# A change to a kernel

A Trainium2 kernel in Tile for eight cores. Each change is traced through the code before it is run; then its result is given, and at the end why.

## The inputs

From the reference program:

~~~python
kernel_name = 'mk_cond_resid_d2_seqx_r2_6880ef'
~~~

The reference program's inputs, by name, type and shape, before any split over the cores:

~~~text
x: bfloat16 [2, 2048, 512]
cond_1024: bfloat16 [2, 512]
L0_cond_W1: bfloat16 [512, 512]
L0_cond_b1: bfloat16 [512]
L0_cond_W2: bfloat16 [512, 512]
L0_cond_b2: bfloat16 [512]
L1_cond_W_z: bfloat16 [512, 512]
L1_cond_U_z: bfloat16 [512, 512]
L1_cond_C_z: bfloat16 [512, 512]
L1_cond_b_z: bfloat16 [512]
L1_cond_W_r: bfloat16 [512, 512]
L1_cond_U_r: bfloat16 [512, 512]
L1_cond_C_r: bfloat16 [512, 512]
L1_cond_b_r: bfloat16 [512]
L1_cond_W: bfloat16 [512, 512]
L1_cond_U: bfloat16 [512, 512]
L1_cond_C: bfloat16 [512, 512]
L1_cond_b: bfloat16 [512]
~~~

## The kernel

This version passes the check below.

~~~python
from concourse import mybir, bass
from concourse.libnrt import PhysicalAddress, get_dma_mask_from_physical, logical_to_physical_core_id
from concourse.masks import make_identity
AF = mybir.ActivationFunctionType
ALU = mybir.AluOpType
F32 = mybir.dt.float32
F16 = mybir.dt.float16
B16 = mybir.dt.bfloat16
GROUPS = [list(range(8))]
NSWEEP = 8
L = 4
TOL = 2.0**-6
def input_shard_spec():
    return {}
def _to_rank0(arm):
    rank = arm.logical % 8
    dst = logical_to_physical_core_id(arm.logical - rank, arm.node_id_4)
    mask = get_dma_mask_from_physical(arm.pa.phys, dst)
    return rank, PhysicalAddress.from_phys(dst, node_id=arm.node_id_4), mask
def kernel(tc, ins, outs):
    nc = tc.nc
    out = outs[0]
    pid = nc.partition_id()
    with tc.sbuf_pool(name="const", bufs=1) as cp, tc.sbuf_pool(name="work", bufs=3) as wp, tc.psum_pool(
        name="ps", bufs=1
    ) as pp:
        def bank(i, shape, dt=F32):
            return pp.tile(shape, dt, name=f"bank{i}", tag=f"b{i}")
        E_ = mybir.EngineType
        cond = cp.tile([2, 512], B16, name="cond")
        braw = cp.tile([8, 128], B16, name="braw")
        braw2 = cp.tile([12, 128], B16, name="braw2")
        w1 = cp.tile([128, 4, 512], B16, name="w1")
        w2 = cp.tile([128, 4, 512], B16, name="w2")
        xs = cp.tile([128, 4, 512], B16, name="xs")
        bias_names = ["L0_cond_b1", "L0_cond_b2", "L1_cond_b_r", "L1_cond_b", "L1_cond_b_z"]
        W, U, CC, P, vme, v2 = {}, {}, {}, {}, {}, {}
        suffix = {"r": "_r", "h": "", "z": "_z"}
        for g in ("z", "h", "r"):
            W[g] = cp.tile([128, 4, 512], B16, name=f"W{g}")
            CC[g] = cp.tile([128, 4, 512], B16, name=f"C{g}")
            U[g] = cp.tile([128, 4, 512], B16, name=f"U{g}")
            P[g] = cp.tile([128, 4, 2, 4, 64], B16, name=f"P{g}")
        idx = (pid % 2) * 4 + pid // 2
        xv = ins["x"].rearrange("b (q p j) f -> (b q) p (j f)", q=4, p=128)
        with tc.manual_schedule(engines={E_.SP}):
            def bias(i):
                dst = braw[4 * i : 4 * i + 4, :] if i < 2 else braw2[4 * i - 8 : 4 * i - 4, :]
                nc.sync.dma_start(out=dst, in_=ins[bias_names[i]].rearrange("(m p) -> m p", p=128))
            def mat(t, nm, lo=0, hi=4):
                nc.sync.dma_start(out=t[:, lo:hi, :], in_=ins[nm].rearrange("(o p) i -> p o i", p=128)[:, lo:hi, :])
            mat(w1, "L0_cond_W1", 0, 2)
            nc.sync.dma_start(out=cond[:], in_=ins["cond_1024"][:, :])
            bias(0)
            mat(w1, "L0_cond_W1", 2, 4)
            bias(1)
            mat(w2, "L0_cond_W2")
            nc.sync.dma_start(out=xs[:].rearrange("p j f -> p (j f)"), in_=xv[bass.ds(idx, 1), :, :].rearrange("a p f -> (a p) f"))
            mat(W["z"], "L1_cond_W_z")
            for i in (4, 3, 2):
                bias(i)
            for t, g, nm in ((CC, "z", "C_z"), (W, "h", "W"), (CC, "h", "C"), (W, "r", "W_r"), (CC, "r", "C_r"), (U, "r", "U_r"), (U, "z", "U_z"), (U, "h", "U")):
                mat(t[g], f"L1_cond_{nm}")
        warm = cp.tile([128, 1], F32, name="warm")
        ident = cp.tile([128, 128], B16, name="ident")
        AxT = cp.tile([128, 2, 4, 66], F16, name="AxT")
        BxT = cp.tile([128, 2, 4, 66], F16, name="BxT")
        Ax = [AxT[:, s] for s in range(2)]
        Bx = [BxT[:, s] for s in range(2)]
        carr = [cp.tile([128, 10, 4], F16, name=f"carr{k}") for k in range(NSWEEP - 1)]
        csend = [cp.tile([128, 4], F16, name=f"csend{k}") for k in range(NSWEEP - 1)]
        bsel = pid % 2
        ops = []
        def at(t, fn, *args):
            ops.append((t, len(ops), fn, args))
        def emit_ops():
            with tc.manual_schedule(engines={E_.PE, E_.Activation, E_.DVE, E_.Pool}):
                for _, _, fn, args in sorted(ops, key=lambda o: o[:2]):
                    fn(*args)
            ops.clear()
        def small(nm, dt=F32, shape=(128, 4, 2)):
            return cp.tile(list(shape), dt, name=nm)
        cT, bT = small("cT", B16), small("bT", F32, (128, 5, 4))
        hpre, hsg, h1 = small("hpre"), small("hsg"), small("h1", B16)
        gpre, gate2, gme = small("gpre"), small("gate2"), small("gme", F32, (128, 4))
        nvz = small("nvz", F32, (128, 4))
        w1T = cp.tile([128, 4, 512], B16, name="w1T")
        w2T = cp.tile([128, 4, 512], B16, name="w2T")
        pst = {}
        def start_dmas():
            make_identity(nc, ident[:])
            nc.gpsimd.memset(AxT[:], 0.0)
            nc.gpsimd.memset(BxT[:], 0.0)
            for t in carr:
                nc.gpsimd.memset(t[:, 0:2, :], 0.0)
            nc.vector.memset(warm[:], 0.0)
            nc.scalar.activation(warm[:], warm[:], AF.Sigmoid)
        def pe_warm(n, bi=7):
            p_ = bank(bi, [128, 128])
            for i in range(n):
                nc.tensor.matmul(p_[:], ident[:], ident[:], start=True, stop=True)
        def pe_cond():
            ps = pst["cond"] = bank(6, [128, 512], B16)
            for k in range(4):
                nc.tensor.transpose(ps[:, 2 * k : 2 * k + 2], cond[:, k * 128 : (k + 1) * 128], ident[:2, :2])
        def pe_bias(late):
            src = braw2 if late else braw
            n = 12 if late else 8
            if late:
                pst["cond"] = bank(6, [128, 512], B16)
            nc.tensor.transpose(pst["cond"][:, 8 : 8 + n], src[:], ident[:n, :n])
        def dve_cond():
            nc.vector.tensor_copy(cT[:].rearrange("p a b -> p (a b)"), pst["cond"][:, 0:8])
        def dve_bias(late):
            dst = bT[:, 2:5, :] if late else bT[:, 0:2, :]
            n = 12 if late else 8
            nc.vector.tensor_copy(dst.rearrange("p a b -> p (a b)"), pst["cond"][:, 8 : 8 + n])
        def pe_tr(w, o, bi):
            p_ = pst["tr"] = bank(bi, [128, 512], B16)
            for i in range(4):
                nc.tensor.transpose(p_[:, i * 128 : (i + 1) * 128], w[:, o, i * 128 : (i + 1) * 128], ident[:])
        def ev_tr(wt_, o):
            dst = wt_[:, :, o * 128 : (o + 1) * 128]
            src = pst["tr"][:].rearrange("p (i c) -> p i c", i=4)
            if o % 2:
                nc.scalar.copy(dst, src)
            else:
                nc.vector.tensor_copy(dst, src)
        def small_mm(wt_, rhs, key, bi, ms=range(4)):
            if 0 in ms:
                pst[key] = bank(bi, [128, 8])
            p_ = pst[key]
            for m in ms:
                for k in range(4):
                    nc.tensor.matmul(p_[:, 2 * m : 2 * m + 2], wt_[:, k, m * 128 : (m + 1) * 128], rhs[:, k, :], start=(k == 0), stop=(k == 3))
        def biased(o, key, row):
            nc.vector.tensor_tensor(o[:], pst[key][:].rearrange("p (m b) -> p m b", b=2), bT[:, row, :].unsqueeze(2).to_broadcast([128, 4, 2]), op=ALU.add)
        def gate_h():
            biased(hpre, "h", 0)
            nc.scalar.activation(hsg[:], hpre[:], AF.Sigmoid)
            nc.vector.tensor_mul(h1[:], hsg[:], hpre[:])
        def gate_g():
            biased(gpre, "g", 1)
            nc.scalar.activation(gate2[:], gpre[:], AF.Sigmoid)
            nc.vector.tensor_scalar_add(gate2[:], gate2[:], 2.0)
            nc.vector.tensor_copy(gme[:].unsqueeze(2), gate2[:, :, bass.ds(bsel, 1)])
        x1t = cp.tile([128, 4, 512], F32, name="x1t")
        gbc = cp.tile([128, 512], F32, name="gbc")
        identf = cp.tile([128, 128], F32, name="identf")
        x1b = cp.tile([128, 4, 512], B16, name="x1b")
        def pe_x(m):
            p_ = pst["x", m] = bank((4, 5, 0, 1)[m], [128, 512], B16)
            for j in range(4):
                nc.tensor.transpose(p_[:, j * 128 : (j + 1) * 128], xs[:, j, m * 128 : (m + 1) * 128], ident[:])
        def ev_x1b(m):
            if m % 2:
                nc.scalar.activation(x1b[:, m, :], pst["x", m][:], AF.Copy, scale=gme[:, m : m + 1])
            else:
                nc.vector.tensor_scalar(x1b[:, m, :], pst["x", m][:], gme[:, m : m + 1], None, op0=ALU.mult)
        def pe_gbc():
            p_ = pst["gbc"] = bank(6, [128, 512])
            for m in range(4):
                nc.tensor.transpose(p_[:, m * 128 : (m + 1) * 128], gme[:, m : m + 1].to_broadcast([128, 128]), identf[:])
        def act_gbc():
            nc.scalar.copy(gbc[:], pst["gbc"][:])
        def pool_x1t(j, h):
            sl = slice(h * 256, (h + 1) * 256)
            nc.gpsimd.tensor_mul(x1t[:, j, sl], xs[:, j, sl], gbc[:, sl])
        izc = cp.tile([128, 4, 512], F16, name="izc")
        ihh = cp.tile([128, 4, 512], F16, name="ihh")
        def v_of(g):
            v2[g], vme[g] = small(f"v2{g}"), small(f"vme{g}", F32, (128, 4))
            biased(v2[g], g, {"r": 2, "h": 3, "z": 4}[g])
            nc.vector.tensor_copy(vme[g][:].unsqueeze(2), v2[g][:, :, bass.ds(bsel, 1)])
            if g == "z":
                nc.vector.tensor_scalar_mul(nvz[:], vme[g][:], -1.0)
        def pe_p(g, m, bi):
            p_ = pst[g, m] = bank(bi, [128, 512])
            for k in range(4):
                nc.tensor.matmul(p_[:], W[g][:, k, m * 128 : (m + 1) * 128], x1b[:, k, :], start=(k == 0), stop=(k == 3))
        def ev_p(g, m, vec):
            dst = P[g][:, :, :, m, :]
            src = pst[g, m][:].rearrange("p (j s c) -> p j s c", j=4, s=2)
            if vec:
                nc.vector.tensor_scalar(dst, src, vme[g][:, m : m + 1], None, op0=ALU.add)
            else:
                nc.scalar.activation(dst, src, AF.Identity, bias=vme[g][:, m : m + 1])
        def act_iz(m):
            nc.scalar.activation(izc[:, m, :], pst["z", m][:], AF.Sigmoid, scale=-1.0, bias=nvz[:, m : m + 1])
        def act_ih(m):
            nc.scalar.activation(ihh[:, m, :], pst["h", m][:], AF.Tanh, bias=vme["h"][:, m : m + 1])
        def pool_ia(m):
            a2 = wp.tile([128, 2, 128], F16, name="ia")
            zv = izc[:, m, :].rearrange("p (a e t) -> p a e t", a=2, e=2)
            nc.gpsimd.tensor_mul(a2[:], zv[:, :, 0, :], zv[:, :, 1, :])
            nc.gpsimd.tensor_mul(
                AxT[:, :, m, 2:66],
                a2[:, 0].rearrange("p (s c) -> p s c", s=2),
                a2[:, 1].rearrange("p (s c) -> p s c", s=2),
            )
        iq = [cp.tile([128, 512], F16, name=f"iq{m}") for m in range(4)]
        def init_uq(ms):
            u_ = {m: wp.tile([128, 512], F16, name="iu") for m in ms}
            for m in ms:
                nc.vector.tensor_mul(u_[m][:], izc[:, m, :], ihh[:, m, :])
            for m in ms:
                nc.vector.tensor_sub(iq[m][:], ihh[:, m, :], u_[m][:])
        def dve_rec(ms):
            t1, q_ = {}, iq
            prev = {m: iq[m][:, 0:128] for m in ms}
            for j in range(1, 4):
                for m in ms:
                    t1[m] = wp.tile([128, 128], F16, name="it")
                    nc.vector.tensor_mul(t1[m][:], izc[:, m, j * 128 : (j + 1) * 128], prev[m])
                for m in ms:
                    if j < 3:
                        t2 = wp.tile([128, 128], F16, name="iv")
                        nc.vector.tensor_add(t2[:], t1[m][:], q_[m][:, j * 128 : (j + 1) * 128])
                        prev[m] = t2[:]
                    else:
                        nc.vector.tensor_add(
                            BxT[:, :, m, 2:66],
                            t1[m][:].rearrange("p (s c) -> p s c", s=2),
                            q_[m][:, j * 128 :].rearrange("p (s c) -> p s c", s=2),
                        )
        S = [[cp.tile([128, 266], F16, name=f"S{s}{i}") for i in range(2)] for s in range(2)]
        def starts(s, i):
            return S[s][i][:, 0:264].rearrange("p (m c) -> p m c", m=4)[:, :, 2:66]
        def ends(s, i):
            return S[s][i][:, 2:266].rearrange("p (m c) -> p m c", m=4)[:, :, 64:65]
        every = cp.tile([128, 8, 4, 512], B16, name="every")
        cnt = cp.tile([128, 4], F16, name="cnt")
        chk = cp.tile([128, 8, 4], F16, name="chk")
        ones = cp.tile([128, 1], F16, name="ones")
        flag = cp.tile([1, 1], mybir.dt.int32, name="flag")
        hfin = izc[:].rearrange("p j (m t) -> p j m t", m=4)
        identh = cp.tile([128, 128], F16, name="identh")
        yt = w2T
        NCAR = len(carr)
        carry_inc = {}
        with tc.collective(
            replica_groups=GROUPS, shared_outs=[t[:, 2:10, :] for t in carr], sems=NCAR
        ) as cc:
            def send_carry(sw, nxt):
                if sw < NCAR:
                    nc.gpsimd.tensor_copy(csend[sw][:].unsqueeze(2), ends(1, nxt))
                    inc = cc.remote_dma_broadcast_einops(carr[sw][:, 2:10, :], csend[sw][:], remote_sem=cc.sems[sw], repeat="R p f -> S p R f")
                    carry_inc[sw] = inc
            def wait_carry(sw):
                cc.wait_inc(cc.sems[sw], carry_inc[sw], acquire=[carr[sw][:, 2:10, :]])
            def scan(s, h, nxt):
                lo, hi = HALF[h]
                f = lambda t: t[:, lo:hi].rearrange("p m c -> p (m c)")
                nc.vector.tensor_tensor_scan(S[s][nxt][:, 1 + lo * 66 : 1 + hi * 66], f(Ax[s]), f(Bx[s]), 0.0, op0=ALU.mult, op1=ALU.add)
                if s == 0:
                    nc.gpsimd.tensor_copy(Bx[1][:, lo:hi, 1:2], ends(0, nxt)[:, lo:hi])
            HALF = ((0, 2), (2, 4))
            at(-0.9, start_dmas)
            at(0.0, nc.gpsimd.memset, cnt[:], 0.0)
            at(0.0, nc.gpsimd.memset, ones[:], 1.0)
            at(0.0, pe_warm, 14)
            at(2.3, pe_cond)
            at(2.6, dve_cond)
            at(4.6, pe_bias, False)
            at(4.75, dve_bias, False)
            at(9.7, pe_bias, True)
            at(9.75, dve_bias, True)
            for o in range(4):
                at(2.5 + 0.4 * o, pe_tr, w1, o, o % 4)
                at(2.8 + 0.4 * o, ev_tr, w1T, o)
                at(3.4 + 0.4 * o, small_mm, w1T, cT, "h", 7, (o,))
                at(4.21 + 0.4 * o, pe_tr, w2, o, o % 4)
                at(4.51 + 0.4 * o, ev_tr, w2T, o)
                at(6.4 + 0.1 * o, small_mm, w2T, h1, "g", 7, (o,))
            at(5.45, pe_warm, 8, 6)
            at(6.72, pe_warm, 5, 6)
            at(5.0, gate_h)
            at(6.9, gate_g)
            at(0.0, nc.scalar.copy, identh[:], ident[:])
            at(0.0, nc.scalar.copy, identf[:], ident[:])
            for m in range(4):
                at(6.85 + 0.25 * m, pe_x, m)
                at(7.3 + 0.25 * m, ev_x1b, m)
            for gi, (g, tv) in enumerate((("z", 9.8), ("h", 13.2), ("r", 15.0))):
                t0 = 8.6 + gi * 4.4
                at(tv, small_mm, CC[g], cT, g, 6)
                at(tv + 0.1, v_of, g)
                for m in range(4):
                    e = t0 + 1.05 * (m + 1)
                    at(e - 1.0, pe_p, g, m, (2, 3, 7, 4, 5, 0, 1)[(gi * 4 + m) % 7])
                    if g == "z":
                        at(max(e, t0 + 1.3) + 0.1 + 0.1 * m, act_iz, m)
                        at(max(e, t0 + 1.3) + 0.2 + 0.1 * m, ev_p, g, m, True)
                        at(max(e, t0 + 1.3) + 0.8 + 0.1 * m, pool_ia, m)
                    elif g == "h":
                        at(e + 0.2, act_ih, m)
                        at(e + 0.8, ev_p, g, m, False)
                        if m < 2:
                            at(e + 1.0, init_uq, (m,))
                        elif m == 3:
                            at(e + 1.5, init_uq, (2, 3))
                        if m % 2:
                            at(e + 1.6, dve_rec, (m - 1, m))
                            for s in range(2):
                                at(e + 1.61 + 3.0 * s * (m == 1) + 0.01 * s, scan, s, m // 2, 1)
                    else:
                        at(e + 0.2, ev_p, g, m, False)
            at(99.0, send_carry, 0, 1)
            emit_ops()
            def mm(p_, g, rhs, with_p):
                if with_p is not None:
                    nc.tensor.matmul(p_[:].rearrange("p m c -> p (m c)"), ident[:], with_p.rearrange("p m c -> p (m c)"), start=True, stop=False)
                for m in range(4):
                    for k in range(4):
                        nc.tensor.matmul(
                            p_[:, m, :], U[g][:, k, m * 128 : (m + 1) * 128], rhs[:, k, :],
                            start=(with_p is None and k == 0), stop=(k == 3 and (m == 3 or with_p is None)),
                        )
            def wt(nm, dt=F16):
                return wp.tile([128, 4, 64], dt, name=nm)
            def pe_piece(j):
                p_ = pst["y"] = bank(6 + j % 2, [128, 512], F16)
                for m in range(4):
                    nc.tensor.transpose(p_[:, m * 128 : (m + 1) * 128], hfin[:, j, m, :], identh[:])
            def dve_piece(j):
                nc.vector.tensor_add(yt[:, j, :], pst["y"][:], x1t[:, j, :])
            def send_piece(j):
                for arm in tc.SwitchCoreId([E_.Pool], n=128):
                    rank, pa, mask = _to_rank0(arm)
                    if rank == 0:
                        if j == 0:
                            co.wait_entry_barrier(synchronizes=[every[:], chk[:]])
                        else:
                            total = 0
                            for src in range(1, 8):
                                phys = logical_to_physical_core_id(arm.logical + src, arm.node_id_4)
                                total += bin(get_dma_mask_from_physical(phys, arm.pa.phys)).count("1")
                            co.wait_inc(co.sems[j - 1], total, acquire=[every[:, 1:8, j - 1, :]])
                    elif j < 4:
                        co.remote_dma(
                            every[:, rank, j, :], yt[:, j, :], remote_sem=co.sems[j],
                            pid=pa.pnc, routing_id=pa.rid, dma_engine_mask=mask,
                        )
            T = 3.7
            offs = ((0.0, 0.66, 1.72), (1.19, 2.38, 3.04))
            st = [starts(s, 1) for s in range(2)]
            A = [None, None]
            tl = [{}, {}]
            def mm_half(s, g, rhs, j, add=True):
                ps_ = [bank(2 * s + h, [128, 2, 64]) for h in range(2)]
                for h, (lo, hi) in enumerate(HALF if add else ()):
                    nc.tensor.matmul(ps_[h][:].rearrange("p m c -> p (m c)"), ident[:], P[g][:, j, s, lo:hi].rearrange("p m c -> p (m c)"), start=True, stop=False)
                for k0, k1 in HALF:
                    for h, (lo, hi) in enumerate(HALF):
                        for m in range(lo, hi):
                            for k in range(k0, k1):
                                nc.tensor.matmul(ps_[h][:, m - lo, :], U[g][:, k, m * 128 : (m + 1) * 128], rhs[:, k, :], start=(not add and k == 0 and m == lo), stop=(k == 3 and m == hi - 1))
                return ps_
            def pe_r(s, j):
                tl[s]["pr"] = mm_half(s, "r", st[s], j, s == 0)
                tl[s]["r"], tl[s]["rp"] = wt(f"r{s}"), wt(f"rp{s}")
                if s == 1:
                    tl[s]["ra"] = wt(f"ra{s}", F32)
            def dve_ra(s, h, j):
                lo, hi = HALF[h]
                nc.vector.tensor_add(tl[s]["ra"][:, lo:hi], tl[s]["pr"][h][:], P["r"][:, j, s, lo:hi])
            def act_r(s, h):
                lo, hi = HALF[h]
                nc.scalar.activation(tl[s]["r"][:, lo:hi], tl[s]["ra"][:, lo:hi] if s else tl[s]["pr"][h][:], AF.Sigmoid)
            def dve_r(s, h):
                lo, hi = HALF[h]
                nc.vector.tensor_mul(tl[s]["rp"][:, lo:hi], tl[s]["r"][:, lo:hi], st[s][:, lo:hi])
            def pe_z(s, j):
                pz = tl[s]["pz"] = bank(4 + s, [128, 4, 64])
                mm(pz, "z", st[s], P["z"][:, j, s] if s else None)
                tl[s]["zc"] = wt(f"zc{s}")
                tl[s]["za"] = pz if s else wt(f"za{s}", F32)
            def dve_za(s, j):
                nc.vector.tensor_add(tl[s]["za"][:], tl[s]["pz"][:], P["z"][:, j, s])
            def act_zc(s):
                nc.scalar.activation(tl[s]["zc"][:], tl[s]["za"][:], AF.Sigmoid, scale=-1.0)
            def pool_a(s, j):
                zc = tl[s]["zc"]
                if j == 0:
                    A[s] = zc[:]
                elif j == 3:
                    nc.gpsimd.tensor_mul(Ax[s][:, :, 2:66], A[s], zc[:])
                else:
                    An = wt(f"A{s}")
                    nc.gpsimd.tensor_mul(An[:], A[s], zc[:])
                    A[s] = An[:]
            def pool_ap(s, cur):
                tl[s]["ap"] = wt(f"ap{s}")
                nc.gpsimd.tensor_mul(tl[s]["ap"][:], A[s], starts(s, cur))
            def pool_w(s):
                tl[s]["w"] = wt(f"w{s}")
                nc.gpsimd.tensor_sub(tl[s]["w"][:], st[s], tl[s]["ap"][:])
            def pe_h(s, j):
                tl[s]["ph"] = mm_half(s, "h", tl[s]["rp"], j)
                tl[s].update(hh=wt(f"hh{s}"), d=wt(f"d{s}"), zd=wt(f"zd{s}"))
            def act_h(s, h):
                lo, hi = HALF[h]
                nc.scalar.activation(tl[s]["hh"][:, lo:hi], tl[s]["ph"][h][:], AF.Tanh)
            def dve_d(s, h, off):
                lo, hi = HALF[h]
                src = tl[s]["w"] if off else st[s]
                nc.vector.tensor_sub(tl[s]["d"][:, lo:hi], src[:, lo:hi], tl[s]["hh"][:, lo:hi])
            def dve_zd(s, h):
                lo, hi = HALF[h]
                nc.vector.tensor_mul(tl[s]["zd"][:, lo:hi], tl[s]["zc"][:, lo:hi], tl[s]["d"][:, lo:hi])
            def dve_pn(s, h, j, last):
                lo, hi = HALF[h]
                if h == 0:
                    tl[s]["pn"] = hfin[:, j, :, s * 64 : (s + 1) * 64] if last else wt(f"pn{s}")[:]
                nc.vector.tensor_add(tl[s]["pn"][:, lo:hi], tl[s]["hh"][:, lo:hi], tl[s]["zd"][:, lo:hi])
                if h == 1:
                    st[s] = tl[s]["pn"]
            def pool_carry(sw):
                wait_carry(sw - 1)
                nc.gpsimd.tensor_copy(
                    Bx[0][:, :, 1:2].rearrange("p m o -> p (m o)"),
                    carr[sw - 1][:, bass.ds(pid, 1), :].rearrange("p o m -> p (o m)"),
                )
            def dve_b(s, h):
                lo, hi = HALF[h]
                nc.vector.tensor_add(Bx[s][:, lo:hi, 2:66], tl[s]["hh"][:, lo:hi], tl[s]["zd"][:, lo:hi])
            def dve_scan(s, h, nxt):
                lo, hi = HALF[h]
                f = lambda t: t[:, lo:hi].rearrange("p m c -> p (m c)")
                nc.vector.tensor_tensor_scan(S[s][nxt][:, 1 + lo * 66 : 1 + hi * 66], f(Ax[s]), f(Bx[s]), 0.0, op0=ALU.mult, op1=ALU.add)
                if s == 0:
                    nc.gpsimd.tensor_copy(Bx[1][:, lo:hi, 1:2], ends(0, nxt)[:, lo:hi])
                if h == 1:
                    st[s] = starts(s, nxt)
            at(4 * T + 0.25, pe_gbc)
            at(4 * T + 1.15, act_gbc)
            for i in range(8):
                at((i // 4 + 1) * (4 * T + 0.5) + 1.3 + 0.7 * (i % 4), pool_x1t, i // 2, i % 2)
            chke = {}
            def accepted(eng, col, a, b, shape):
                d, q, e = (wp.tile(shape, F16, name=f"ck{col}{i}") for i in range(3))
                eng.tensor_sub(d[:], a, b)
                eng.tensor_mul(q[:], d[:], d[:])
                eng.tensor_scalar(e[:], q[:], TOL * TOL, None, op0=ALU.is_le)
                chke[col] = e
            def count(col):
                e = chke[col]
                with nc.allow_low_precision("counts up to 256 are exact in fp16"):
                    nc.vector.tensor_reduce(
                        cnt[:, col : col + 1], e[:], axis=mybir.AxisListType.XY if len(e.shape) == 3 else mybir.AxisListType.X, op=ALU.add
                    )
            def check_stream(eng, s, cur):
                nxt_start = S[s][cur][:, 2:266].rearrange("p (m c) -> p m c", m=4)[:, :, 1:65]
                accepted(eng, s, hfin[:, 3, :, s * 64 : (s + 1) * 64], nxt_start, [128, 4, 64])
            def check_carry(cur):
                got = carr[NSWEEP - 2][:, bass.ds(pid, 1), :].rearrange("p o m -> p (o m)")
                accepted(nc.gpsimd, 2, got, starts(0, cur)[:, :, 0:1].rearrange("p m o -> p (m o)"), [128, 4])
            chk_inc = []
            def send_check():
                chk_inc.append(co.remote_dma_broadcast_einops(chk[:], cnt[:], remote_sem=co.sems[4], repeat="R p f -> S p R f"))
            def wait_check():
                co.wait_inc(co.sems[4], chk_inc[0], acquire=[chk[:]])
            def verdict():
                tot = wp.tile([128, 1], F32, name="tot")
                bad = wp.tile([128, 1], F16, name="bad")
                nc.vector.tensor_reduce(tot[:], chk[:], axis=mybir.AxisListType.XY, op=ALU.add)
                nc.vector.tensor_scalar(bad[:], tot[:], 8 * (2 * 256 + 4) - 0.5, None, op0=ALU.is_lt)
                p_ = bank(0, [128, 1])
                nc.tensor.matmul(p_[0:1, :], bad[:], ones[:], start=True, stop=True)
                nc.vector.tensor_copy(flag[:], p_[0:1, :])
            def plan(sw):
                last = sw == NSWEEP - 1
                cur, nxt = sw % 2, (sw + 1) % 2
                for j in range(L):
                    base = ((sw - 1) * L + j) * T + (sw - 1) * 0.5
                    end = j == L - 1 and not last
                    for s in range(2):
                        tr, tz, th = (base + o for o in offs[s])
                        at(tr, pe_r, s, j)
                        at(tz, pe_z, s, j)
                        at(th, pe_h, s, j)
                        ra = 0.0 if s == 0 else 0.38
                        for h in range(2):
                            if s == 1:
                                at(tr + 0.60 + 0.19 * h, dve_ra, s, h, j)
                            at(tr + 0.73 + ra + (0.33 if s else 0.16) * h, act_r, s, h)
                            at(tr + 1.10 + ra + (0.28 if s else 0.14) * h, dve_r, s, h)
                            at(th + 0.73 + 0.16 * h, act_h, s, h)
                            at(th + 1.02 + 0.14 * h, dve_d, s, h, end)
                            at(th + 1.30 + 0.14 * h, dve_zd, s, h)
                        za = tz + (0.73 if s == 0 else 0.40)
                        if s == 0:
                            at(za, dve_za, s, j)
                        at(za + 0.47, act_zc, s)
                        if not last:
                            at(za + 0.80, pool_a, s, j)
                            if j == L - 2:
                                at(za + 0.81, pool_ap, s, cur)
                            if j == L - 1:
                                at(tr + 0.01, pool_w, s)
                        for h in range(2):
                            if end:
                                at(th + 1.58 + 0.14 * h, dve_b, s, h)
                                at(th + 1.73 + 0.2 * h, dve_scan, s, h, nxt)
                            else:
                                at(th + 1.58 + 0.14 * h, dve_pn, s, h, j, last)
                        if end:
                            if s == 0:
                                at(base + 0.9, pool_carry, sw)
                            else:
                                at(th + 2.0, send_carry, sw, nxt)
                    if last:
                        at(base + T + 1.7, pe_piece, j)
                        at(base + T + 2.2, dve_piece, j)
                        at(base + T + 2.9, send_piece, j)
                        if j == L - 1:
                            at(base + 1.0, check_carry, cur)
                            at(base + 2.0, count, 2)
                            at(base + 3.7, check_stream, nc.gpsimd, 0, cur)
                            at(base + T + 2.3, check_stream, nc.vector, 1, cur)
                            at(base + T + 2.4, count, 0)
                            at(base + T + 2.5, count, 1)
                            at(base + T + 3.0, send_check)
                            at(base + T + 3.1, send_piece, L)
                            at(base + T + 5.9, wait_check)
                            at(base + T + 6.0, verdict)
            for sw in range(1, NSWEEP - 1):
                plan(sw)
            at((NSWEEP - 2) * (L * T + 0.5) + 3.0, wait_carry, NSWEEP - 2)
            emit_ops()
        with tc.collective(replica_groups=GROUPS, shared_outs=[every[:], chk[:]], sems=5) as co:
            plan(NSWEEP - 1)
            emit_ops()
        ov = out.rearrange("b (q p j) f -> b q p j f", q=4, p=128)
        for arm in tc.SwitchCoreId([E_.SP], n=128):
            if arm.logical % 8:
                continue
            for j in range(4):
                nc.sync.dma_start(out=ov[0, 0, :, j, :], in_=yt[:, j, :])
                ev = every[:, :, j, :].rearrange("p (q b) f -> p q b f", b=2)
                nc.sync.dma_start(out=ov[0, 1:4, :, j, :].rearrange("q p f -> p q f"), in_=ev[:, 1:4, 0, :])
                nc.sync.dma_start(out=ov[1, :, :, j, :].rearrange("q p f -> p q f"), in_=ev[:, :, 1, :])
        fail = nc.values_load(flag[0:1, 0:1], min_val=0, max_val=128)
        xblk = ins["x"].rearrange("b (n p) f -> (b n) p f", p=128)
        oblk = out.rearrange("b (n p) f -> (b n) p f", p=128)
        with tc.If(fail > 0), tc.sbuf_pool(name="fb", bufs=1) as fb:
            hs = fb.tile([128, 4, 2], F32, name="hs")
            h16 = fb.tile([128, 4, 2], F16, name="h16")
            nc.vector.memset(hs[:], 0.0)
            nc.vector.memset(h16[:], 0.0)
            xf = fb.tile([128, 128, 4, 2], F32, name="xf")
            xh = fb.tile([128, 4, 2, 128], B16, name="xh")
            yb = fb.tile([128, 128, 4, 2], B16, name="yb")
            PB = {"r": fb.tile([128, 128, 4, 2], F32, name="PBr")}
            for i, g in enumerate(("z", "h")):
                PB[g] = x1t[:, 2 * i : 2 * i + 2, :].rearrange("p a (t m b) -> p (a t) m b", m=4, b=2)
            with tc.For_i(0, 16, 1) as tb:
                for b in range(2):
                    xb = fb.tile([128, 512], B16, name=f"xb{b}")
                    nc.sync.dma_start(out=xb[:], in_=xblk[bass.ds(tb + 16 * b, 1), :, :].rearrange("a p f -> (a p) f"))
                    p_ = bank(4 + b, [128, 512], B16)
                    for m in range(4):
                        sl = slice(m * 128, (m + 1) * 128)
                        nc.tensor.transpose(p_[:, sl], xb[:, sl], ident[:])
                        nc.vector.tensor_scalar(xf[:, :, m, b], p_[:, sl], gate2[:, m, b : b + 1], None, op0=ALU.mult)
                        nc.vector.tensor_copy(xh[:, m, b, :], xf[:, :, m, b])
                for g in P:
                    for m in range(4):
                        p_ = bank(m, [128, 256])
                        for k in range(4):
                            nc.tensor.matmul(p_[:], W[g][:, k, m * 128 : (m + 1) * 128], xh[:, k].rearrange("p b t -> p (b t)"), start=(k == 0), stop=(k == 3))
                        for b in range(2):
                            nc.vector.tensor_scalar(PB[g][:, :, m, b], p_[:, b * 128 : (b + 1) * 128], v2[g][:, m, b : b + 1], None, op0=ALU.add)
                with tc.For_i(0, 128, 1) as t:
                    def pre(g, rhs, bi):
                        p_ = bank(bi, [128, 4, 2])
                        for m in range(4):
                            for k in range(4):
                                nc.tensor.matmul(p_[:, m, :], U[g][:, k, m * 128 : (m + 1) * 128], rhs[:, k, :], start=(k == 0), stop=(k == 3))
                        a_ = fb.tile([128, 4, 2], F32, name=f"a{g}")
                        nc.vector.tensor_add(a_[:].unsqueeze(1), p_[:].unsqueeze(1), PB[g][:, bass.ds(t, 1), :, :])
                        return a_
                    rr, rp, zc, hh, dd = (fb.tile([128, 4, 2], F16 if i == 1 else F32, name=f"f{i}") for i in range(5))
                    nc.scalar.activation(rr[:], pre("r", h16, 0)[:], AF.Sigmoid)
                    nc.vector.tensor_mul(rp[:], rr[:], hs[:])
                    nc.scalar.activation(zc[:], pre("z", h16, 1)[:], AF.Sigmoid, scale=-1.0)
                    nc.scalar.activation(hh[:], pre("h", rp, 2)[:], AF.Tanh)
                    nc.vector.tensor_sub(dd[:], hs[:], hh[:])
                    nc.vector.tensor_mul(dd[:], dd[:], zc[:])
                    nc.vector.tensor_add(hs[:], hh[:], dd[:])
                    nc.vector.tensor_copy(h16[:], hs[:])
                    nc.vector.tensor_add(yb[:, bass.ds(t, 1), :, :], hs[:].unsqueeze(1), xf[:, bass.ds(t, 1), :, :])
                for b in range(2):
                    p_ = bank(6 + b, [128, 512], B16)
                    for m in range(4):
                        nc.tensor.transpose(p_[:, m * 128 : (m + 1) * 128], yb[:, :, m, b], ident[:])
                    yo = fb.tile([128, 512], B16, name=f"yo{b}")
                    nc.vector.tensor_copy(yo[:], p_[:])
                    nc.sync.dma_start(out=oblk[bass.ds(tb + 16 * b, 1), :, :].rearrange("a p f -> (a p) f"), in_=yo[:])
~~~

## The check

Each version is built for the chip and then run in the instruction-level simulator with its race detector on. The run must end, and the outputs must be finite and agree with the reference within bounds. A version can fail by a data race, a semaphore race, a deadlock, NaN or inf, wrong values, a read of memory that it has not written, or a refusal by the build. The simulator fills memory that was never written with NaN and refuses most reads of bytes that still belong to an earlier tile. Tile gives a tile its slot at its first write; tiles of one tag take their slots in the order in which the code first writes them, while other ready work may be reordered; a deadlock over slots is found when the kernel is built.

## Change 1, to the kernel above

~~~diff
--- before.py
+++ after.py
@@ -307,15 +307,31 @@
                         at(e + 0.2, ev_p, g, m, False)
             at(99.0, send_carry, 0, 1)
             emit_ops()
-            def mm(p_, g, rhs, with_p):
-                if with_p is not None:
-                    nc.tensor.matmul(p_[:].rearrange("p m c -> p (m c)"), ident[:], with_p.rearrange("p m c -> p (m c)"), start=True, stop=False)
+            ps = {}
+            def fill(s, g, j, hs):
+                flat = lambda t: t.rearrange("p m c -> p (m c)")
+                if g == "z":
+                    ps[s, g] = bank(4 + s, [128, 4, 64])
+                    nc.vector.tensor_copy(flat(ps[s, g][:]), flat(P[g][:, j, s]))
+                    return
+                if 0 in hs:
+                    ps[s, g] = [bank(2 * s + h, [128, 2, 64]) for h in range(2)]
+                for h in hs:
+                    lo, hi = HALF[h]
+                    nc.scalar.copy(flat(ps[s, g][h][:]), flat(P[g][:, j, s, lo:hi]))
+            def mm_z(s, rhs, j):
+                p_ = ps.pop((s, "z"), None)
+                fresh = p_ is None
+                if fresh:
+                    p_ = bank(4 + s, [128, 4, 64])
+                    nc.tensor.matmul(p_[:].rearrange("p m c -> p (m c)"), ident[:], P["z"][:, j, s].rearrange("p m c -> p (m c)"), start=True, stop=False)
                 for m in range(4):
                     for k in range(4):
                         nc.tensor.matmul(
-                            p_[:, m, :], U[g][:, k, m * 128 : (m + 1) * 128], rhs[:, k, :],
-                            start=(with_p is None and k == 0), stop=(k == 3 and (m == 3 or with_p is None)),
+                            p_[:, m, :], U["z"][:, k, m * 128 : (m + 1) * 128], rhs[:, k, :],
+                            start=False, stop=(k == 3 and m == 3), skip_group_check=not fresh,
                         )
+                return p_
             def wt(nm, dt=F16):
                 return wp.tile([128, 4, 64], dt, name=nm)
             def pe_piece(j):
@@ -341,44 +357,40 @@
                             every[:, rank, j, :], yt[:, j, :], remote_sem=co.sems[j],
                             pid=pa.pnc, routing_id=pa.rid, dma_engine_mask=mask,
                         )
-            T = 3.7
-            offs = ((0.0, 0.66, 1.72), (1.19, 2.38, 3.04))
+            T = 3.44
             st = [starts(s, 1) for s in range(2)]
             A = [None, None]
             tl = [{}, {}]
-            def mm_half(s, g, rhs, j, add=True):
-                ps_ = [bank(2 * s + h, [128, 2, 64]) for h in range(2)]
-                for h, (lo, hi) in enumerate(HALF if add else ()):
-                    nc.tensor.matmul(ps_[h][:].rearrange("p m c -> p (m c)"), ident[:], P[g][:, j, s, lo:hi].rearrange("p m c -> p (m c)"), start=True, stop=False)
+            def mm_half(s, g, rhs, j):
+                ps_ = ps.pop((s, g), None)
+                fresh = ps_ is None
+                if fresh:
+                    ps_ = [bank(2 * s + h, [128, 2, 64]) for h in range(2)]
+                    for h, (lo, hi) in enumerate(HALF):
+                        nc.tensor.matmul(ps_[h][:].rearrange("p m c -> p (m c)"), ident[:], P[g][:, j, s, lo:hi].rearrange("p m c -> p (m c)"), start=True, stop=False)
                 for k0, k1 in HALF:
                     for h, (lo, hi) in enumerate(HALF):
                         for m in range(lo, hi):
                             for k in range(k0, k1):
-                                nc.tensor.matmul(ps_[h][:, m - lo, :], U[g][:, k, m * 128 : (m + 1) * 128], rhs[:, k, :], start=(not add and k == 0 and m == lo), stop=(k == 3 and m == hi - 1))
+                                nc.tensor.matmul(
+                                    ps_[h][:, m - lo, :], U[g][:, k, m * 128 : (m + 1) * 128], rhs[:, k, :],
+                                    start=False, stop=(k == 3 and m == hi - 1), skip_group_check=not fresh,
+                                )
                 return ps_
             def pe_r(s, j):
-                tl[s]["pr"] = mm_half(s, "r", st[s], j, s == 0)
+                tl[s]["pr"] = mm_half(s, "r", st[s], j)
                 tl[s]["r"], tl[s]["rp"] = wt(f"r{s}"), wt(f"rp{s}")
-                if s == 1:
-                    tl[s]["ra"] = wt(f"ra{s}", F32)
-            def dve_ra(s, h, j):
-                lo, hi = HALF[h]
-                nc.vector.tensor_add(tl[s]["ra"][:, lo:hi], tl[s]["pr"][h][:], P["r"][:, j, s, lo:hi])
             def act_r(s, h):
                 lo, hi = HALF[h]
-                nc.scalar.activation(tl[s]["r"][:, lo:hi], tl[s]["ra"][:, lo:hi] if s else tl[s]["pr"][h][:], AF.Sigmoid)
+                nc.scalar.activation(tl[s]["r"][:, lo:hi], tl[s]["pr"][h][:], AF.Sigmoid)
             def dve_r(s, h):
                 lo, hi = HALF[h]
                 nc.vector.tensor_mul(tl[s]["rp"][:, lo:hi], tl[s]["r"][:, lo:hi], st[s][:, lo:hi])
             def pe_z(s, j):
-                pz = tl[s]["pz"] = bank(4 + s, [128, 4, 64])
-                mm(pz, "z", st[s], P["z"][:, j, s] if s else None)
+                tl[s]["pz"] = mm_z(s, st[s], j)
                 tl[s]["zc"] = wt(f"zc{s}")
-                tl[s]["za"] = pz if s else wt(f"za{s}", F32)
-            def dve_za(s, j):
-                nc.vector.tensor_add(tl[s]["za"][:], tl[s]["pz"][:], P["z"][:, j, s])
             def act_zc(s):
-                nc.scalar.activation(tl[s]["zc"][:], tl[s]["za"][:], AF.Sigmoid, scale=-1.0)
+                nc.scalar.activation(tl[s]["zc"][:], tl[s]["pz"][:], AF.Sigmoid, scale=-1.0)
             def pool_a(s, j):
                 zc = tl[s]["zc"]
                 if j == 0:
@@ -474,41 +486,39 @@
                 for j in range(L):
                     base = ((sw - 1) * L + j) * T + (sw - 1) * 0.5
                     end = j == L - 1 and not last
+                    jn = (j + 1) % L
                     for s in range(2):
-                        tr, tz, th = (base + o for o in offs[s])
-                        at(tr, pe_r, s, j)
-                        at(tz, pe_z, s, j)
-                        at(th, pe_h, s, j)
-                        ra = 0.0 if s == 0 else 0.38
+                        hb = base + s * T / 2
+                        at(hb, pe_r, s, j)
+                        at(hb + 0.53, pe_z, s, j)
+                        at(hb + 1.10, pe_h, s, j)
+                        at(hb + 1.26, act_zc, s)
                         for h in range(2):
-                            if s == 1:
-                                at(tr + 0.60 + 0.19 * h, dve_ra, s, h, j)
-                            at(tr + 0.73 + ra + (0.33 if s else 0.16) * h, act_r, s, h)
-                            at(tr + 1.10 + ra + (0.28 if s else 0.14) * h, dve_r, s, h)
-                            at(th + 0.73 + 0.16 * h, act_h, s, h)
-                            at(th + 1.02 + 0.14 * h, dve_d, s, h, end)
-                            at(th + 1.30 + 0.14 * h, dve_zd, s, h)
-                        za = tz + (0.73 if s == 0 else 0.40)
-                        if s == 0:
-                            at(za, dve_za, s, j)
-                        at(za + 0.47, act_zc, s)
+                            at(hb + 0.60 + 0.16 * h, act_r, s, h)
+                            at(hb + 0.95 + 0.13 * h, dve_r, s, h)
+                            at(hb + 1.79 + 0.16 * h, act_h, s, h)
+                            at(hb + 2.09 + 0.14 * h, dve_d, s, h, end)
+                            at(hb + 2.37 + 0.14 * h, dve_zd, s, h)
+                            if end:
+                                at(hb + 2.93 + 0.13 * h, dve_b, s, h)
+                                at(hb + 3.07 + 0.20 * h, dve_scan, s, h, nxt)
+                            else:
+                                at(hb + 2.93 + 0.13 * h, dve_pn, s, h, j, last)
+                            if not (last and j == L - 1):
+                                at(hb + 2.11 + 0.53 * h, fill, s, "r", jn, (h,))
+                        if not (last and j == L - 1):
+                            at(hb + (3.4 if end else 3.2), fill, s, "z", jn, ())
                         if not last:
-                            at(za + 0.80, pool_a, s, j)
+                            at(hb + 1.55, pool_a, s, j)
                             if j == L - 2:
-                                at(za + 0.81, pool_ap, s, cur)
+                                at(hb + 2.19, pool_ap, s, cur)
                             if j == L - 1:
-                                at(tr + 0.01, pool_w, s)
-                        for h in range(2):
-                            if end:
-                                at(th + 1.58 + 0.14 * h, dve_b, s, h)
-                                at(th + 1.73 + 0.2 * h, dve_scan, s, h, nxt)
-                            else:
-                                at(th + 1.58 + 0.14 * h, dve_pn, s, h, j, last)
+                                at(base + (1.1 if s == 0 else 2.33), pool_w, s)
                         if end:
                             if s == 0:
-                                at(base + 0.9, pool_carry, sw)
+                                at(base + 1.5, pool_carry, sw)
                             else:
-                                at(th + 2.0, send_carry, sw, nxt)
+                                at(hb + 3.5, send_carry, sw, nxt)
                     if last:
                         at(base + T + 1.7, pe_piece, j)
                         at(base + T + 2.2, dve_piece, j)
~~~

### Trace

1. The hunks in order.
 - Hunk 1: `mm` goes. `ps`, `fill` and `mm_z` arrive. They touch tags b0 to b5 (r on b(2s+h), z on b(4+s)) and `P[g][:, j, s]`, with new DVE and ACT writes into PSUM.
 - Hunk 2: T becomes 3.44 and `offs` goes. `mm_half` takes an already filled pair from `ps` or opens a fresh one. `dve_ra`, `dve_za` and the SBUF tiles `ra`, `za` go. `act_r` and `act_zc` read PSUM directly.
 - Hunk 3: the sweep's times are rewritten, with `jn = (j + 1) % L`, r fills, z fills, and moved `pool_w`, `pool_carry`, `send_carry`. No semaphore is added or removed.

2. Names and operands. `mm` was called only by `pe_z`, which now calls `mm_z`. Calls to `dve_ra` and `dve_za` vanish along with their definitions, and `offs` has no other reader. The `ps` inside `pe_cond` is local. `P[g]` is `[128, 4, 2, 4, 64]`, so `P[g][:, j, s]` is `[128,4,64]`, flattening to 256 against a `[128,4,64]` bank. The half `[:, j, s, lo:hi]` flattens to 128 against `[128,2,64]`. All destinations are fp32, so the Trainium skill's PSUM page rule that VectorE and ScalarE write 4-byte dtypes holds. Sources are bf16 in SBUF. Z occupies 1024 bytes of a 2048-byte bank.

3. Do matmuls with `start=False` add onto engine-written data? The PSUM page states that engine writes neither set nor clear the written bits, and that a matmul without the first flag adds where the bit is set and overwrites where it is clear. It warns that only a zero seed is safe either way, so a nonzero `P` seed needs bits known to be set, and each bank's history decides.

 Banks 0 to 3: at sweep 1, j=0, `ps` is empty, so r is fresh. The `ident` matmul with `start=True` covers columns 0 to 127 and sets their bits. `pe_h` never finds an entry, because `fill` is called only with "r" and "z"; h is fresh each trip, clearing the bank and setting columns 0 to 127 again. The next r fill writes exactly 0 to 127, all with set bits. The r matmuls add to the seed. The same holds for every later trip.

4. Banks 4 and 5. Sweep 1, j=0 opens z fresh: one `ident` matmul with `start=True` over 256 columns sets bits 0 to 255. Every later z is filled, so those bits must survive all 27 following trips. Does anything clear them? In the steady part, `pe_gbc` uses bank 6, `pe_piece` 6 and 7, and `verdict` bank 0 at the end. The users of 4 and 5, `pe_x` and `pe_p`, belong to the first batch, emitted before. The fallback comes afterwards. No first-flag matmul lands in 4 or 5 between, and the page says `last_mm` has no effect on the bits. The seed is therefore added to, not lost.

5. Does each filled value match the step that consumes it? At j=0 the fill takes `P[..][:, 1]`, at j=2 `[:, 3]`, and at j=3 jn=0 for the next sweep. After sweep 6, j=3, `ps` keeps both entries over `emit_ops()` and into the second collective, where sweep 7, j=0 pops them. Sweep 7, j=3 fills nothing, by `if not (last and j == L - 1)`, so no filled tile is left on b0 when `verdict` takes that tag.

6. Slot order with bufs=1. In one trip of a stream: `pe_r` 0, `act_r` 0.60 and 0.76, `pe_h` 1.10, `act_h` 1.79 and 1.95, r fill 2.11 and 2.64, next `pe_r` 3.44. The r tiles are last read before h is first written. Could the h=0 fill create the second tile too early? It calls `bank` for both halves at 2.11, but the old h tile's reads ended at 1.95, and the second half is written at 2.64 with no other b(2s+1) tile between. For z: `pe_z` 0.53, `act_zc` 1.26, fill 3.2 or 3.4, next `pe_z` 3.97, or 4.47 across a sweep. Every slot release depends only on instructions emitted earlier, so no slot cycle forms.

7. Engine ordering on those banks. Is a fill ordered against PE? Fill is written by ACT or DVE, accumulated by PE and read by ACT, all through the same tile object, so Tile places the waits. The fill waits on release of the old tile's ACT reads. Streams use disjoint banks (0,1,4 against 2,3,5), so no two engines share a bank unordered.

8. Emission-time state. `st[s]` is set by `dve_pn` h=1 at hb+3.06 or `dve_scan` h=1 at hb+3.27, ahead of the next `pe_r` at hb+3.44 or hb+3.94. For s=1, `pool_w` sits at base+2.33, and the previous `dve_pn` for s=1 at base-3.44+1.72+3.06 = base+1.34, so it reads the new `st[1]`. For s=0 that write is at base-0.38 and `pool_w` at base+1.1. `dve_d` reads `w` at base+2.09 and base+3.81, both later. `pool_ap` at hb+2.19 follows `pool_a` at hb+1.55 in trip j=2, so `A` holds three factors as the `w` formula needs.
 `pool_a` follows `act_zc` (1.26), and `dve_zd` (2.37) does too. `pool_a` at j=3 writes `Ax` at 1.55, and the scan reads it at 3.07. `hh`, `d` and `zd` are renewed at `pe_h`, hb+4.54, after `dve_zd` has used `d` at 2.51 and `dve_pn` or `dve_b` has used `hh` and `zd` at 3.06. Work tags have three slots and each tile spans at most one further trip.

9. Carries. `pool_carry` at base+1.5 writes `Bx[0]` column 1 before the scan at base+3.07. `send_carry(sw)` at hb+3.5 follows the second scan half at hb+3.27, and `carry_inc[sw]` is set a sweep before its wait. The closing wait is at 6*(4*3.44+0.5)+3.0 = 88.56; sweep 6 sends at 23*3.44+2.5+1.72+3.5 = 86.84. So `carry_inc[6]` exists. Each wait still precedes only work that needs it, and the send it awaits is earlier on every core.

10. Remaining consumers under T=3.44. `pe_gbc` 14.01, `act_gbc` 14.91, first `pool_x1t` 14.26+1.3 = 15.56: in order. In the last sweep `hfin[:, 3]` is complete at base+3.06 for s=0 and base+4.78 for s=1; `check_stream` runs at base+3.7 and base+5.74, and `pe_piece` at base+5.14. Counts 0 and 1 at base+5.84 and 5.94 precede `send_check` at base+6.44.

11. Forecast. No certain fault emerged. The riskiest new access is the accumulate onto the DVE-written z seed in banks 4 and 5, whose bits must come from a single matmul 27 trips earlier. It closes on `start=True, stop=False` in the fresh branch of `mm_z`, which covers all 256 columns, with no later first-flag matmul in those banks. For r, the fresh h group restores the bits each trip. What stays open is the builder's acceptance of `skip_group_check`, which the printed lines do not contradict. The expected result is a pass.

Verdict before the run: it passes the check (chance of passing: 85 in 100).

### Result

The version passed the check.

## Why change 1 passed

A near version read memory that it had not written, or went out of bounds:

~~~text
concourse.bass_interp.WorkerFailure: Worker process crashed during simulation: 1 (exit code 1), 2 (exit code 1), 3 (exit code 1), 4 (exit code 1), 5 (exit code 1), 6 (exit code 1), 7 (exit code 1), 8 (exit code 1)
Worker 1 raised RuntimeError: Attempt to read data for sbuf tensor rp0_621 (id: 108) accessed memory that's uninitialized
(The other workers' errors are in this exception's `raised`, and on stderr.)
~~~

From that version to this one:

~~~diff
--- before.py
+++ after.py
@@ -492,5 +492,5 @@
                         at(hb, pe_r, s, j)
                         at(hb + 0.53, pe_z, s, j)
-                        at(hb + 1.06, pe_h, s, j)
+                        at(hb + 1.10, pe_h, s, j)
                         at(hb + 1.26, act_zc, s)
                         for h in range(2):
~~~

The place most easily broken is the order in which `rp` is written and read. `emit_ops` sorts by time and calls in that order, and Tile tracks dependences in code order, so a read emitted ahead of its write does not wait for it.

`dve_r` writes `tl[s]["rp"][:, lo:hi]` at `hb + 0.95 + 0.13 * h`: 0.95 for `HALF[0]`, 1.08 for `HALF[1]`. `pe_h` passes `tl[s]["rp"]` to `mm_half`, whose `k` loops read `rhs[:, k, :]` for all four `k`. `at(hb + 1.10, pe_h, s, j)` emits that read after both halves, by 0.02.

The near version had `pe_h` at 1.06, between 0.95 and 1.08. Its matmuls with `k` 2 and 3 were emitted before the write of `rp[:, 2:4]`. The message names `rp0_621`, uninitialized; likely this is the first trip of stream 0, though it names no instruction. This rule comes from the code and the message.

The PSUM seeds also hold. The PSUM page says a matmul without the first flag adds where the bit is set. The fresh `ident` matmuls, then every later matmul on the same columns, keep those bits set, and between the opening r and z groups and `verdict` only the h group's `start=True` clears one of banks 0 to 5, setting its 128 columns again.

On a chip. No chip run of this version is shown, and a pass in the simulator leaves that open.

The trace in hindsight. The forecast was right, mainly through steps 3 and 4 on the written bits. Step 11 has one false claim: "whose bits must come from a single matmul 27 trips earlier". Per stream, the 16 z matmuls of each trip write the same 256 columns, and any matmul write sets the bits, so the preceding trip also supplies them.

The 0.02 margin between `dve_r` h=1 (1.08) and `pe_h` (1.10) was never checked: step 6 lists 1.10 only for bank order, and step 8 checks `st`, `w`, `hh` but not `rp`. The other numbers recount correctly. Step 9's "Each wait still precedes only work that needs it" is too strong: `wait_inc` by default holds no engine, and in `pool_carry` it is the copy out of `carr` that waits, with Pool work that does not need the carry, such as `pool_a` at base+1.55, queued behind it. The pass settles step 11's doubt about `skip_group_check`; that acceptance rested on unprinted builder code.

To carry over. When a change retimes operations that are sorted before being emitted, compare the latest write time of each tile, over all its halves, with the emission time of the instruction that reads the whole tile.
